# Recommendation-model tower: embedding lookups, pairwise dot products and a three-layer MLP

A Trainium2 kernel in raw Bass, and a series of changes to it. Each change is traced through the code, then its result is given.

The kernel handles 2048 samples in eight blocks of 256, each engine running its own list of steps with a `Fori` loop over blocks 1 to 6, and hand-placed semaphores order the engines against each other. GpSimd gathers 18 features row by row, while nine features of 1000 rows are looked up by one-hot matmuls against tables split into a high and a low part. TensorE transposes the gathered rows and forms a 27 by 27 matrix of dot products per sample; ScalarE copies these into `gram`, and the sync queue stores `gram` to `gram_dram` and loads the wanted pairs back into `z`. ScalarE and VectorE split `z` into `z_parts`, and the three layers for block b run inside the step of block b + 1, or after the last step for block 7. Several buffers are doubled by block parity `p`, and semaphore counts grow with the block number.

## The inputs

The reference program's inputs, by name, type and shape:

~~~text
dense_ctx: float32 [2048, 16]
ids: int32 [2048, 27]
tbl_0: float32 [12500, 128]
tbl_1: float32 [1250, 128]
tbl_2: float32 [1250, 128]
tbl_3: float32 [12500, 128]
tbl_4: float32 [12500, 128]
tbl_5: float32 [1250, 128]
tbl_6: float32 [1250, 128]
tbl_7: float32 [1000, 128]
tbl_8: float32 [1000, 128]
tbl_9: float32 [12500, 128]
tbl_10: float32 [125000, 128]
tbl_11: float32 [1250, 128]
tbl_12: float32 [12500, 128]
tbl_13: float32 [12500, 128]
tbl_14: float32 [12500, 128]
tbl_15: float32 [12500, 128]
tbl_16: float32 [1000, 128]
tbl_17: float32 [1000, 128]
tbl_18: float32 [1000, 128]
tbl_19: float32 [1000, 128]
tbl_20: float32 [1250, 128]
tbl_21: float32 [1000, 128]
tbl_22: float32 [1000, 128]
tbl_23: float32 [1250, 128]
tbl_24: float32 [1000, 128]
tbl_25: float32 [1250, 128]
tbl_26: float32 [1000, 128]
W_top1: float32 [367, 512]
b_top1: float32 [512]
W_top2: float32 [512, 256]
b_top2: float32 [256]
W_top3: float32 [256, 1]
~~~

## The kernel

This version passes the check below.

~~~python
import concourse.bass as bass
from concourse import mybir
from contextlib import ExitStack
VOCAB = [12500, 1250, 1250, 12500, 12500, 1250, 1250, 1000, 1000, 12500, 125000, 1250, 12500, 12500,
         12500, 12500, 1000, 1000, 1000, 1000, 1250, 1000, 1000, 1250, 1000, 1250, 1000]
F = len(VOCAB)
D = 128
SAMPLES = 2048
DENSE = 16
H1, H2 = 512, 256
P = 128
BLOCK = 256
BLOCKS = SAMPLES // BLOCK
HALVES = BLOCK // P
CHUNKS = 8
PICKED = [f for f in range(F) if VOCAB[f] == 1000][:9]
GATHERED = [f for f in range(F) if f not in PICKED]
ROWS = 1000 // CHUNKS
PLACES = GATHERED + PICKED
NG, NP = len(GATHERED), len(PICKED)
ROWS_T = F + NP
GROUP = 3
GROUPS = NG // GROUP
TBANKS = HALVES * GROUPS
PBANKS = (NP + 1) // 2
ONEHOTS = 4
QUADS = 4
SPAN = BLOCK // QUADS
HSPAN = P // QUADS
FILL = 16
GBANKS = BLOCK // (QUADS * FILL)
RING = (F - 1) // 2
WRAPPED = F + RING
ZCHUNKS = 3
AROWS = F // ZCHUNKS
ZROWS = AROWS * RING
DROWS = [0, 5, 11]
DFROM = [0, 0, 5]
N1, N2 = H1 // P, H2 // P
def pair_rows():
    rows = []
    for c in range(ZCHUNKS):
        for k in range(1, RING + 1):
            for a in range(c * AROWS, (c + 1) * AROWS):
                i, j = PLACES[a], PLACES[(a + k) % F]
                i, j = max(i, j), min(i, j)
                rows.append(i * (i - 1) // 2 + j)
    return rows
def row_of(place, p):
    return NP + place if p else F - 1 - place
def dlrm_tower(nc, ids_g, ids_p, tables, dense_t, w1_pairs, w1_dense, b1, w2, b2, w3, out):
    f32, f32r = mybir.dt.float32, mybir.dt.float32r
    i32, f16 = mybir.dt.int32, mybir.dt.float16
    ALU = mybir.AluOpType
    ACT = mybir.ActivationFunctionType
    ctx = ExitStack()
    with ctx:
        def sb(name, shape, dt):
            return ctx.enter_context(nc.sbuf_tensor(name, shape, dt))
        def pb(name):
            return ctx.enter_context(nc.psum_tensor(name, [P, 512], f32))
        def sem(name):
            return ctx.enter_context(nc.semaphore(name))
        idx = sb("idx", [P, 2, HALVES, NG], i32)
        emb = sb("emb", [P, 2, HALVES, NG, D], f32)
        emb_t = sb("emb_t", [P, ROWS_T, BLOCK], f32)
        parts = sb("parts", [ROWS, NP, 2, CHUNKS, D], f32r)
        ids_wide = sb("ids_wide", [ROWS, 2, 2 * BLOCK], i32)
        ids_half = sb("ids_half", [ROWS, 2, 2 * BLOCK], f16)
        row_int = sb("row_int", [P, CHUNKS], i32)
        row_no = sb("row_no", [P, CHUNKS], f32)
        onehot = sb("onehot", [ROWS, ONEHOTS, 2 * BLOCK], f32r)
        ident = sb("ident", [P, P], f32)
        gram = sb("gram", [P, F, SPAN], f32)
        z = sb("z", [P, ZCHUNKS, BLOCK], f32)
        z_parts = sb("z_parts", [P, 2, ZCHUNKS, BLOCK], f32r)
        w1_parts = sb("w1_parts", [P, 2, ZCHUNKS, H1], f32r)
        w2_parts = sb("w2_parts", [P, 2, N1, H2], f32r)
        w3_sb = sb("w3_sb", [P, N2], f32)
        b1_sb = sb("b1_sb", [P, N1], f32)
        b2_sb = sb("b2_sb", [P, N2], f32)
        hid = sb("hid", [P, 2, BLOCK], f32)
        hid1_parts = sb("hid1_parts", [P, 2, N1, BLOCK], f32r)
        y_sb = sb("y_sb", [P, BLOCKS, HALVES], f32)
        stage = emb_t[0:ROWS, NP:F].rearrange("p f s -> p (f s)")
        STAGES = (F - NP) * BLOCK // (CHUNKS * D)
        w1_stage = emb_t[:, F:ROWS_T].rearrange("p f s -> p (f s)")
        w2_stage = gram[:].rearrange("p f s -> p (f s)")
        gram_dram = nc.dram_tensor("gram_dram", (2, QUADS, 32, WRAPPED, SPAN), f32, kind="Internal").ap()
        p_turn = [pb(f"p_turn{i}") for i in range(2)]
        p_pick = [pb(f"p_pick{i}") for i in range(2)]
        p_gram = [pb(f"p_gram{i}") for i in range(2)]
        p_mlp = [pb(f"p_mlp{i}") for i in range(2)]
        table_in = [sem(f"table_in{i}") for i in range(STAGES)]
        weights_in = sem("weights_in")
        idx_in = [sem(f"idx_in{i}") for i in range(2)]
        wide_in = [sem(f"wide_in{i}") for i in range(2)]
        gathers_begun = sem("gathers_begun")
        gathered = [[[sem(f"gathered{p}{h}{g}") for g in range(GROUPS)] for h in range(HALVES)]
                    for p in range(2)]
        z_in = sem("z_in")
        ident_zeroed = sem("ident_zeroed")
        ident_made = sem("ident_made")
        rows_counted = sem("rows_counted")
        rows_known = sem("rows_known")
        gram_zeroed = sem("gram_zeroed")
        table_high = sem("table_high")
        table_split = sem("table_split")
        weight_high = sem("weight_high")
        weight_split = sem("weight_split")
        ids_halved = sem("ids_halved")
        onehot_made = sem("onehot_made")
        onehot_used = sem("onehot_used")
        picked_copied = sem("picked_copied")
        turned = sem("turned")
        turned_copied = sem("turned_copied")
        gram_done = sem("gram_done")
        gram_copied = sem("gram_copied")
        gram_stored = sem("gram_stored")
        z_high = sem("z_high")
        z_split = sem("z_split")
        sum1_done = sem("sum1_done")
        hid1_out = sem("hid1_out")
        hid1_high = sem("hid1_high")
        hid1_split = sem("hid1_split")
        sum2_done = sem("sum2_done")
        hid2_out = sem("hid2_out")
        y_done = sem("y_done")
        y_copied = sem("y_copied")
        y_stored = sem("y_stored")
        WEIGHT_LOADS = ZCHUNKS + 2 + 4
        WEIGHT_PIECES = ZCHUNKS + 1
        Z_LOADS = ZCHUNKS * QUADS + 2
        ZK = [ZROWS + d for d in DROWS]
        def before(b, p, u):
            return b - 1, 1 - p, (u + p - 1)
        def after(b, p, u):
            return b + 1, 1 - p, (u + p)
        def embeddings(p, place, n, sample, samples):
            step = row_of(1, p) - row_of(0, p)
            return bass.AP(emb_t, row_of(place, p) * BLOCK + sample,
                           [[ROWS_T * BLOCK, P], [step * BLOCK, n]] + ([[1, samples]] if samples > 1 else []))
        def is_(b, n):
            return isinstance(b, int) and b == n
        def blocks(eng, step):
            step(0, 0, 0)
            with eng.Fori(0, BLOCKS // 2 - 1) as i:
                step(i * 2 + 1, 1, i)
                step(i * 2 + 2, 0, i + 1)
            step(BLOCKS - 1, 1, BLOCKS // 2 - 1)
        def tables_of(w):
            return range(2 * w, min(2 * w + 2, NP))
        block = ctx.enter_context(nc.Block())
        @block.sync
        def _(sp):
            def load_idx(b, p):
                sp.dma_start(idx[:, p], ids_g[bass.ds(b, 1)].rearrange("o p h g -> (o p) h g"))\
                    .then_inc(idx_in[p], 16)
            def load_wide(b, p, w):
                n = len(tables_of(w))
                sp.dma_start(ids_wide[:, (p + w) % 2, 0:n * BLOCK],
                             ids_p[bass.ds(b, 1), 2 * w:2 * w + n].rearrange("o n s -> o (n s)")
                             .broadcast_to([ROWS, n * BLOCK])).then_inc(wide_in[(p + w) % 2], 16)
            def load_table(n):
                if n >= STAGES:
                    sp.wait_ge(table_split, n - STAGES + 1)
                sp.dma_start(stage[:, n % STAGES * CHUNKS * D:(n % STAGES + 1) * CHUNKS * D],
                             tables[PICKED[n]].rearrange("(p c) d -> p (c d)", c=CHUNKS))\
                    .then_inc(table_in[n % STAGES], 16)
            load_idx(0, 0)
            for w in range(PBANKS):
                if w >= 2:
                    sp.wait_ge(ids_halved, w - 1)
                load_wide(0, 0, w)
                for n in tables_of(w):
                    load_table(n)
            for c in range(ZCHUNKS):
                sp.dma_start(w1_stage[0:ZROWS, c * H1:(c + 1) * H1], w1_pairs[c * ZROWS:(c + 1) * ZROWS, :])\
                    .then_inc(weights_in, 16)
                if DROWS[c]:
                    sp.dma_start(w1_stage[ZROWS:ZK[c], c * H1:(c + 1) * H1],
                                 w1_dense[DFROM[c]:DFROM[c] + DROWS[c], :]).then_inc(weights_in, 16)
            sp.dma_start(w2_stage[:, 0:N1 * H2].rearrange("p (k n) -> p k n", k=N1),
                         w2.rearrange("(k p) n -> p k n", p=P)).then_inc(weights_in, 16)
            with nc.allow_non_contiguous_dma(reason="small vectors, one value per partition"):
                sp.dma_start(w3_sb[:], w3.rearrange("(k p) o -> p (k o)", p=P)).then_inc(weights_in, 16)
                sp.dma_start(b1_sb[:], b1.rearrange("(k p) -> p k", p=P)).then_inc(weights_in, 16)
                sp.dma_start(b2_sb[:], b2.rearrange("(k p) -> p k", p=P)).then_inc(weights_in, 16)
            for w in range(2):
                sp.wait_ge(ids_halved, PBANKS + w - 1)
                load_wide(1, 1, w)
            def step(b, p, u):
                if not is_(b, BLOCKS - 1):
                    if not is_(b, 0):
                        sp.wait_ge(turned, b * TBANKS)
                    load_idx(b + 1, 1 - p)
                    for w in range(2, PBANKS + 2):
                        sp.wait_ge(ids_halved, (b + 1) * PBANKS + (w - 1))
                        if w < PBANKS:
                            load_wide(b + 1, 1 - p, w)
                        else:
                            load_wide(b + 2, p, w - PBANKS)
                sp.wait_ge(gram_copied, (b + 1) * GBANKS)
                rows = gram_dram[p].rearrange("q a b s -> (q a) b s")
                sp.dma_start(rows[:, 0:F], gram[:]).then_inc(gram_stored, 16)
                sp.dma_start(rows[:, F:WRAPPED], gram[:, 0:RING]).then_inc(gram_stored, 16)
                sp.wait_ge(gram_stored, (b + 1) * 32)
                for c in range(ZCHUNKS):
                    for q in range(QUADS):
                        a = c * AROWS
                        at = a if p else F - 1 - a
                        step = WRAPPED if p else -WRAPPED
                        pairs = bass.AP(gram_dram.tensor,
                                        (((p * QUADS + q) * 32 + at) * WRAPPED + a + 1) * SPAN,
                                        [[SPAN, RING], [(step + 1) * SPAN, AROWS], [1, SPAN]])
                        sp.dma_start(z[0:ZROWS, c, q * SPAN:(q + 1) * SPAN], pairs).then_inc(z_in, 16)
                    if DROWS[c]:
                        sp.dma_start(z[ZROWS:ZK[c], c],
                                     dense_t[DFROM[c]:DFROM[c] + DROWS[c], bass.ds(b, 1), :]
                                     .rearrange("d o s -> d (o s)")).then_inc(z_in, 16)
            blocks(sp, step)
            for w in range(2):
                sp.wait_ge(wide_in[w], 16 * (BLOCKS * PBANKS // 2 + 1))
            sp.wait_ge(y_copied, BLOCKS + 1)
            sp.dma_start(out, y_sb[:].rearrange("p b h -> p (b h)")).then_inc(y_stored, 16)
            sp.wait_ge(y_stored, 16)
        @block.gpsimd
        def _(pool):
            pool.iota(row_int[:], pattern=[[1, CHUNKS]], base=0, channel_multiplier=CHUNKS)\
                .then_inc(rows_counted, 1)
            pool.memset(ident[:], 0.0).then_inc(ident_zeroed, 1)
            pool.wait_ge(ident_zeroed, 1)
            pool.affine_select(out=ident[:], in_=ident[:], compare_op=ALU.not_equal, fill=1.0, base=0,
                               pattern=[[-1, P]], channel_multiplier=1).then_inc(ident_made, 1)
            def step(b, p, u):
                pool.wait_ge(idx_in[p], (u + 1) * 16)
                pool.sem_inc(gathers_begun, 1)
                for h in range(HALVES):
                    for g in range(NG):
                        pool.indirect_dma_start(
                            emb[:, p, h, g], None, tables[GATHERED[g]],
                            bass.IndirectOffsetOnAxis(idx[:, p, h, g:g + 1], 0),
                        ).then_inc(gathered[p][h][g // GROUP], 16)
            blocks(pool, step)
        @block.tensor
        def _(pe):
            def turn(b, p, u, h):
                for g in range(GROUPS):
                    r = h * GROUPS + g
                    pe.wait_ge(gathered[p][h][g], (u + 1) * (16 * GROUP))
                    if not (is_(b, 0) and r < 2):
                        pe.wait_ge(turned_copied, b * TBANKS + (r - 1))
                    for k in range(GROUP):
                        last = pe.transpose(p_turn[r % 2][:, k * P:(k + 1) * P],
                                            emb[:, p, h, g * GROUP + k], ident[:])
                    last.then_inc(turned, 1)
            def grams(b, p, h):
                pe.wait_ge(turned_copied, b * TBANKS + (h + 1) * GROUPS)
                if h == 0:
                    pe.wait_ge(picked_copied, (b + 1) * PBANKS)
                for part in range(HSPAN // FILL):
                    v = h * (HSPAN // FILL) + part
                    if not (is_(b, 0) and v < 2):
                        pe.wait_ge(gram_copied, b * GBANKS + (v - 1))
                    for k in range(FILL):
                        for q in range(QUADS):
                            s = h * P + q * HSPAN + part * FILL + k
                            e = emb_t[:, 0 if p == 0 else NP:F if p == 0 else ROWS_T, s]
                            last = pe.matmul(p_gram[v % 2][32 * q:32 * q + F, k * F:(k + 1) * F],
                                             e, e, start=True, stop=True)
                    last.then_inc(gram_done, 1)
            def pick(b, p, u, w):
                if is_(b, 0):
                    pe.wait_ge(table_split, tables_of(w)[-1] + 1)
                if not (is_(b, 0) and w < 2):
                    pe.wait_ge(picked_copied, b * PBANKS + (w - 1))
                for c in range(CHUNKS):
                    pe.wait_ge(onehot_made, b * (CHUNKS * PBANKS) + (CHUNKS * w + c + 1))
                    for n in tables_of(w):
                        cols = slice(n % 2 * BLOCK, (n % 2 + 1) * BLOCK)
                        for part in range(2):
                            last = pe.matmul(p_pick[(p + w) % 2][:, cols], parts[:, n, part, c],
                                             onehot[:, c % ONEHOTS, cols],
                                             start=c == 0 and part == 0 and n % 2 == 0,
                                             stop=c == CHUNKS - 1 and part == 1, skip_group_check=True)
                    last.then_inc(onehot_used, 1)
            def layer1(b, p, u):
                pe.wait_ge(z_split, (b + 1) * ZCHUNKS)
                for n in range(N1):
                    if n == 0:
                        pe.wait_ge(y_copied, b + 1)
                    elif n >= 2:
                        pe.wait_ge(hid1_out, b * N1 + (n - 1))
                    for c in range(ZCHUNKS):
                        for wp, zp in ((0, 0), (0, 1), (1, 0)):
                            last = pe.matmul(p_mlp[n % 2][:, 0:BLOCK],
                                             w1_parts[0:ZK[c], wp, c, n * P:(n + 1) * P],
                                             z_parts[0:ZK[c], zp, c], start=c == 0 and wp == zp == 0,
                                             stop=c == ZCHUNKS - 1 and wp == 1)
                    last.then_inc(sum1_done, 1)
            def layer2(b):
                pe.wait_ge(hid1_split, (b + 1) * N1)
                for m in range(N2):
                    for n in range(N1):
                        for wp, hp in ((0, 0), (0, 1), (1, 0)):
                            last = pe.matmul(p_mlp[m][:, 0:BLOCK], w2_parts[:, wp, n, m * P:(m + 1) * P],
                                             hid1_parts[:, hp, n], start=n == 0 and wp == hp == 0,
                                             stop=n == N1 - 1 and wp == 1)
                    last.then_inc(sum2_done, 1)
            def layer3(b):
                pe.wait_ge(hid2_out, (b + 1) * N2)
                for s in range(HALVES):
                    for m in range(N2):
                        last = pe.matmul(p_mlp[0][:, s:s + 1], hid[:, m, s * P:(s + 1) * P],
                                         w3_sb[:, m:m + 1], start=m == 0, stop=m == N2 - 1)
                last.then_inc(y_done, 1)
            def step(b, p, u):
                nxt, old = after(b, p, u), before(b, p, u)
                more, has_old = not is_(b, BLOCKS - 1), not is_(b, 0)
                turn(b, p, u, 0)
                grams(b, p, 0)
                if more:
                    pick(*nxt, 0)
                if has_old:
                    layer1(*old)
                if more:
                    pick(*nxt, 1)
                if has_old:
                    layer2(old[0])
                if more:
                    pick(*nxt, 2)
                if has_old:
                    layer3(old[0])
                if more:
                    pick(*nxt, 3)
                turn(b, p, u, 1)
                if more:
                    pick(*nxt, 4)
                grams(b, p, 1)
            pe.wait_ge(ident_made, 1)
            pe.wait_ge(gram_zeroed, 1)
            for w in range(PBANKS):
                pick(0, 0, 0, w)
            pe.wait_ge(weight_split, WEIGHT_PIECES)
            blocks(pe, step)
            layer1(BLOCKS - 1, 1, 0)
            layer2(BLOCKS - 1)
            layer3(BLOCKS - 1)
        @block.scalar
        def _(act):
            def halve_ids(b, p, u, w):
                cols = slice(0, len(tables_of(w)) * BLOCK)
                s = (p + w) % 2
                act.wait_ge(wide_in[s], u * (16 * PBANKS) + 16 * ((PBANKS * p + w) // 2 + 1))
                act.activation(ids_half[:, s, cols], ids_wide[:, s, cols], ACT.Copy).then_inc(ids_halved, 1)
            def copy_picked(b, p, w):
                n = tables_of(w)
                act.wait_ge(onehot_used, b * (CHUNKS * PBANKS) + CHUNKS * (w + 1))
                act.activation(embeddings(p, NG + n[0], len(n), 0, BLOCK),
                               p_pick[(p + w) % 2][:, 0:len(n) * BLOCK].rearrange("p (n s) -> p n s", s=BLOCK),
                               ACT.Copy).then_inc(picked_copied, 1)
            def copy_turned(b, p, h):
                for g in range(GROUPS):
                    r = h * GROUPS + g
                    act.wait_ge(turned, b * TBANKS + (r + 1))
                    act.activation(embeddings(p, g * GROUP, GROUP, h * P, P),
                                   p_turn[r % 2][:, 0:GROUP * P].rearrange("p (k s) -> p k s", k=GROUP),
                                   ACT.Copy).then_inc(turned_copied, 1)
            def copy_gram(b, p, h):
                for part in range(HSPAN // FILL):
                    v = h * (HSPAN // FILL) + part
                    act.wait_ge(gram_done, b * GBANKS + (v + 1))
                    if v == 0 and not is_(b, 0):
                        act.wait_ge(gram_stored, b * 32)
                    columns = bass.AP(gram, (0 if p else F - 1) * SPAN + v * FILL,
                                      [[F * SPAN, P], [SPAN if p else -SPAN, F], [1, FILL]])
                    act.activation(columns, p_gram[v % 2][:, 0:FILL * F].rearrange("p (k f) -> p f k", f=F),
                                   ACT.Copy)\
                        .then_inc(gram_copied, 1)
            def high_of_z(b):
                act.wait_ge(z_in, (b + 1) * (16 * Z_LOADS))
                for c in range(ZCHUNKS):
                    act.activation(z_parts[0:ZK[c], 0, c], z[0:ZK[c], c], ACT.Copy).then_inc(z_high, 1)
            def layer1_out(b):
                for n in range(N1):
                    act.wait_ge(sum1_done, b * N1 + (n + 1))
                    if n >= 2:
                        act.wait_ge(hid1_split, b * N1 + (n - 1))
                    act.activation(hid[:, n % 2], p_mlp[n % 2][:, 0:BLOCK], ACT.Relu, bias=b1_sb[:, n:n + 1])\
                        .then_inc(hid1_out, 1)
                    act.wait_ge(hid1_out, b * N1 + (n + 1))
                    act.activation(hid1_parts[:, 0, n], hid[:, n % 2], ACT.Copy).then_inc(hid1_high, 1)
            def layer2_out(b):
                for m in range(N2):
                    act.wait_ge(sum2_done, b * N2 + (m + 1))
                    act.activation(hid[:, m], p_mlp[m][:, 0:BLOCK], ACT.Relu, bias=b2_sb[:, m:m + 1])\
                        .then_inc(hid2_out, 1)
            for w in range(PBANKS):
                for n in tables_of(w):
                    act.wait_ge(table_in[n % STAGES], 16 * (n // STAGES + 1))
                    act.activation(parts[:, n, 0].rearrange("p c d -> p (c d)"),
                                   stage[:, n % STAGES * CHUNKS * D:(n % STAGES + 1) * CHUNKS * D], ACT.Copy)\
                        .then_inc(table_high, 1)
                    if n == 2 * w:
                        if w >= 2:
                            copy_picked(0, 0, w - 2)
                        halve_ids(0, 0, 0, w)
            act.wait_ge(weights_in, 16 * WEIGHT_LOADS)
            for c in range(ZCHUNKS):
                act.activation(w1_parts[0:ZK[c], 0, c], w1_stage[0:ZK[c], c * H1:(c + 1) * H1], ACT.Copy)\
                    .then_inc(weight_high, 1)
            act.activation(w2_parts[:, 0].rearrange("p k n -> p (k n)"), w2_stage[:, 0:N1 * H2], ACT.Copy)\
                .then_inc(weight_high, 1)
            for w in range(PBANKS - 2, PBANKS):
                copy_picked(0, 0, w)
            act.wait_ge(table_split, NP)
            act.wait_ge(weight_split, WEIGHT_PIECES)
            def step(b, p, u):
                nxt, old = after(b, p, u), before(b, p, u)
                more, has_old = not is_(b, BLOCKS - 1), not is_(b, 0)
                if more:
                    halve_ids(*nxt, 0)
                    halve_ids(*nxt, 1)
                copy_turned(b, p, 0)
                copy_gram(b, p, 0)
                if has_old:
                    high_of_z(old[0])
                if more:
                    copy_picked(nxt[0], nxt[1], 0)
                    halve_ids(*nxt, 2)
                if has_old:
                    layer1_out(old[0])
                if more:
                    copy_picked(nxt[0], nxt[1], 1)
                    halve_ids(*nxt, 3)
                if has_old:
                    layer2_out(old[0])
                if more:
                    copy_picked(nxt[0], nxt[1], 2)
                    halve_ids(*nxt, 4)
                    copy_picked(nxt[0], nxt[1], 3)
                copy_turned(b, p, 1)
                if more:
                    copy_picked(nxt[0], nxt[1], 4)
                copy_gram(b, p, 1)
            blocks(act, step)
            high_of_z(BLOCKS - 1)
            layer1_out(BLOCKS - 1)
            layer2_out(BLOCKS - 1)
        @block.vector
        def _(dve):
            def make(b, p, w, chunks):
                cols = slice(0, len(tables_of(w)) * BLOCK)
                if chunks[0] == 0:
                    dve.wait_ge(ids_halved, b * PBANKS + (w + 1))
                for c in chunks:
                    if not (is_(b, 0) and w == 0 and c < ONEHOTS):
                        dve.wait_ge(onehot_used, b * (CHUNKS * PBANKS) + (CHUNKS * w + c - ONEHOTS + 1))
                    dve.tensor_scalar(onehot[:, c % ONEHOTS, cols], ids_half[:, (p + w) % 2, cols],
                                      row_no[0:ROWS, c:c + 1], None, ALU.is_equal).then_inc(onehot_made, 1)
            early, late = range(0, ONEHOTS), range(ONEHOTS, CHUNKS)
            def low_of_z(b):
                dve.wait_ge(z_high, (b + 1) * ZCHUNKS)
                for c in range(ZCHUNKS):
                    dve.tensor_tensor(z_parts[0:ZK[c], 1, c], z[0:ZK[c], c],
                                      z_parts[0:ZK[c], 0, c].bitcast(f32), ALU.subtract).then_inc(z_split, 1)
            def low_of_hid1(b):
                for n in range(N1):
                    dve.wait_ge(hid1_high, b * N1 + (n + 1))
                    dve.tensor_tensor(hid1_parts[:, 1, n], hid[:, n % 2], hid1_parts[:, 0, n].bitcast(f32),
                                      ALU.subtract).then_inc(hid1_split, 1)
            def copy_y(b):
                dve.wait_ge(y_done, b + 1)
                dve.tensor_copy(y_sb[:, bass.ds(b, 1)].rearrange("p o h -> p (o h)"),
                                p_mlp[0][:, 0:HALVES]).then_inc(y_copied, 1)
            dve.memset(y_sb[:], 0.0).then_inc(y_copied, 1)
            dve.memset(p_gram[0][:], 0.0)
            dve.memset(p_gram[1][:], 0.0).then_inc(gram_zeroed, 1)
            dve.wait_ge(rows_counted, 1)
            dve.tensor_copy(row_no[:], row_int[:]).then_inc(rows_known, 1)
            dve.wait_ge(rows_known, 1)
            for w in range(PBANKS):
                for n in tables_of(w):
                    dve.wait_ge(table_high, n + 1)
                    dve.tensor_tensor(parts[:, n, 1].rearrange("p c d -> p (c d)"),
                                      stage[:, n % STAGES * CHUNKS * D:(n % STAGES + 1) * CHUNKS * D],
                                      parts[:, n, 0].rearrange("p c d -> p (c d)").bitcast(f32),
                                      ALU.subtract).then_inc(table_split, 1)
                make(0, 0, w, range(CHUNKS))
            dve.wait_ge(weight_high, WEIGHT_PIECES)
            for c in range(ZCHUNKS):
                dve.tensor_tensor(w1_parts[0:ZK[c], 1, c], w1_stage[0:ZK[c], c * H1:(c + 1) * H1],
                                  w1_parts[0:ZK[c], 0, c].bitcast(f32), ALU.subtract).then_inc(weight_split, 1)
            dve.tensor_tensor(w2_parts[:, 1].rearrange("p k n -> p (k n)"), w2_stage[:, 0:N1 * H2],
                              w2_parts[:, 0].rearrange("p k n -> p (k n)").bitcast(f32),
                              ALU.subtract).then_inc(weight_split, 1)
            def step(b, p, u):
                (n, np_, _), old = after(b, p, u), before(b, p, u)
                more, has_old = not is_(b, BLOCKS - 1), not is_(b, 0)
                if more:
                    make(n, np_, 0, early)
                if has_old:
                    low_of_z(old[0])
                if more:
                    make(n, np_, 0, late)
                    make(n, np_, 1, early)
                if has_old:
                    low_of_hid1(old[0])
                if more:
                    make(n, np_, 1, late)
                    make(n, np_, 2, range(CHUNKS))
                    make(n, np_, 3, early)
                if has_old:
                    copy_y(old[0])
                if more:
                    make(n, np_, 3, late)
                    make(n, np_, 4, range(CHUNKS))
            blocks(dve, step)
            low_of_z(BLOCKS - 1)
            low_of_hid1(BLOCKS - 1)
            copy_y(BLOCKS - 1)
def kernel(**inputs):
    import numpy as _np
    import concourse.bacc as _bacc
    from concourse import mybir as _mybir
    from concourse.bass_utils import run_bass_kernel_spmd as _run
    nc = _bacc.Bacc("TRN2", target_bir_lowering=False, num_devices=1)
    given = {n: _np.asarray(a) for n, a in inputs.items()}
    ids = given["ids"]
    laid = {
        "ids_g": ids[:, GATHERED].reshape(BLOCKS, HALVES, P, NG).transpose(0, 2, 1, 3),
        "ids_p": _np.concatenate([ids[:, PICKED], _np.zeros((BLOCK, NP), ids.dtype)])
        .reshape(BLOCKS + 1, BLOCK, NP).transpose(0, 2, 1),
        "dense_t": given["dense_ctx"].reshape(BLOCKS, HALVES, QUADS, HSPAN, DENSE)
        .transpose(4, 0, 2, 1, 3).reshape(DENSE, BLOCKS, BLOCK),
        "w1_pairs": given["W_top1"][pair_rows()],
        "w1_dense": given["W_top1"][F * (F - 1) // 2:],
        "b1": given["b_top1"], "w2": given["W_top2"], "b2": given["b_top2"], "w3": given["W_top3"],
    }
    laid |= {f"tbl_{f}": given[f"tbl_{f}"] for f in range(F)}
    arrays, ap = {}, {}
    for name, a in laid.items():
        a = _np.ascontiguousarray(a)
        arrays[f"in_{name}"] = a
        ap[name] = nc.dram_tensor(f"in_{name}", a.shape, _mybir.dt.from_np(a.dtype), kind="ExternalInput").ap()
    out = nc.dram_tensor("out_y", (P, BLOCKS * HALVES), _mybir.dt.float32, kind="ExternalOutput").ap()
    dlrm_tower(nc, ap["ids_g"], ap["ids_p"], [ap[f"tbl_{f}"] for f in range(F)], ap["dense_t"],
               ap["w1_pairs"], ap["w1_dense"], ap["b1"], ap["w2"], ap["b2"], ap["w3"], out)
    y = _run(nc, [arrays], core_ids=[0]).results[0]["out_y"]
    y = y.reshape(QUADS // HALVES, HALVES, HSPAN, BLOCKS, HALVES).transpose(3, 1, 4, 0, 2)
    return _np.ascontiguousarray(y.reshape(SAMPLES, 1))
~~~

## The check

Each version is built for the chip and then run in the instruction-level simulator with its race detector on. The run must end, and the outputs must be finite and agree with the reference within bounds. A version can fail by a data race (a PSUM bank conflict among them), a semaphore race, a deadlock, NaN or inf, wrong values, a read of memory that it has not written, or a refusal by the build. The simulator fills memory that was never written with NaN and refuses most reads of bytes that still belong to an earlier tile.

## Change 1, to the kernel above

~~~diff
--- before.py
+++ after.py
@@ -39,12 +39,11 @@
 N1, N2 = H1 // P, H2 // P
 def pair_rows():
     rows = []
-    for c in range(ZCHUNKS):
+    for a in range(F):
         for k in range(1, RING + 1):
-            for a in range(c * AROWS, (c + 1) * AROWS):
-                i, j = PLACES[a], PLACES[(a + k) % F]
-                i, j = max(i, j), min(i, j)
-                rows.append(i * (i - 1) // 2 + j)
+            i, j = PLACES[a], PLACES[(a + k) % F]
+            i, j = max(i, j), min(i, j)
+            rows.append(i * (i - 1) // 2 + j)
     return rows
 def row_of(place, p):
     return NP + place if p else F - 1 - place
@@ -205,6 +204,8 @@
                 sp.dma_start(rows[:, 0:F], gram[:]).then_inc(gram_stored, 16)
                 sp.dma_start(rows[:, F:WRAPPED], gram[:, 0:RING]).then_inc(gram_stored, 16)
                 sp.wait_ge(gram_stored, (b + 1) * 32)
+                if not is_(b, 0):
+                    sp.wait_ge(z_split, b * ZCHUNKS)
                 for c in range(ZCHUNKS):
                     for q in range(QUADS):
                         a = c * AROWS
@@ -212,15 +213,13 @@
                         step = WRAPPED if p else -WRAPPED
                         pairs = bass.AP(gram_dram.tensor,
                                         (((p * QUADS + q) * 32 + at) * WRAPPED + a + 1) * SPAN,
-                                        [[SPAN, RING], [(step + 1) * SPAN, AROWS], [1, SPAN]])
+                                        [[(step + 1) * SPAN, AROWS], [SPAN, RING], [1, SPAN]])
                         sp.dma_start(z[0:ZROWS, c, q * SPAN:(q + 1) * SPAN], pairs).then_inc(z_in, 16)
                     if DROWS[c]:
                         sp.dma_start(z[ZROWS:ZK[c], c],
                                      dense_t[DFROM[c]:DFROM[c] + DROWS[c], bass.ds(b, 1), :]
                                      .rearrange("d o s -> d (o s)")).then_inc(z_in, 16)
             blocks(sp, step)
-            for w in range(2):
-                sp.wait_ge(wide_in[w], 16 * (BLOCKS * PBANKS // 2 + 1))
             sp.wait_ge(y_copied, BLOCKS + 1)
             sp.dma_start(out, y_sb[:].rearrange("p b h -> p (b h)")).then_inc(y_stored, 16)
             sp.wait_ge(y_stored, 16)
~~~

The change makes the place the outer loop in `pair_rows` and the outer dimension in `pairs`, adds a `z_split` wait before the `z` loads, and drops the closing `wide_in` waits. Two things are to be checked: whether the rows of `w1_pairs` and `z` follow one order in every chunk, and whether every `load_wide` transfer is properly accounted for when the kernel ends without those waits.

The new `pair_rows` puts place `a` with offset `k` at row 13 * a + k - 1, so chunk c owns places 9c to 9c + 8 in 117 rows. The new `pairs` has `AROWS` outside `RING`, which lays the rows of `z` out the same way. The two orders agree.

Each `wide_in` receives 21 loads, or 336. The last two are the padding block's `load_wide(b + 2, p, w - PBANKS)` calls in the step of block 6. The largest waits in `halve_ids`, block 7 with w of 3 and 4, ask for 3 * 80 + 80 = 320. With the closing waits gone, no wait in the kernel counts the `wide_in` increments of those two transfers, so the kernel can end without anything having waited for those increments.

The build comes before any run. For `p` of 0, `step` is -40, so the leading pair of `pairs` is [-39 * 64, 9], a backward walk through `gram_dram`. The compiler takes a backward step through DRAM in a later dimension but not in dimension 0. The first `z` load of block 0 already has this shape, so the build refuses it.

Verdict: the build refuses it.

Result: the version was refused by the build.

~~~text
ValueError: I-103: neuron-cc cannot compile the DMA traced at kernel.py:217. Its source access pattern on gram_dram is [[-2496, 9], [64, 13], [1, 64]] ([step, count] in elements, after Bass reshaped it to match the other side), starting at element 66624. Dim 0 has a step of -2496, and only a later dim may step backwards through DRAM. Issue one DMA for each step of dim 0, or copy in forward order and reorder afterwards (a matmul with a flipped identity reverses the partitions of finite values).
  line 548, in kernel: y = _run(nc, [arrays], core_ids=[0]).results[0]["out_y"]
~~~

## Change 2, to the kernel above

~~~diff
--- before.py
+++ after.py
@@ -379,6 +379,8 @@
                         .then_inc(gram_copied, 1)
             def high_of_z(b):
                 act.wait_ge(z_in, (b + 1) * (16 * Z_LOADS))
+                if is_(b, BLOCKS - 1):
+                    act.wait_ge(sum1_done, b * N1)
                 for c in range(ZCHUNKS):
                     act.activation(z_parts[0:ZK[c], 0, c], z[0:ZK[c], c], ACT.Copy).then_inc(z_high, 1)
             def layer1_out(b):
~~~

The change makes `high_of_z` wait on `sum1_done` before it writes `z_parts` for the last block. Two things are to be checked: whether `sum1_done` reaches `b * N1` without needing anything the scalar queue issues after that wait, and whether in the other blocks `layer1` has finished reading `z_parts` before `high_of_z` overwrites it.

Inside `blocks`, `high_of_z` receives `old[0]`, which is a loop expression or 6, so the new wait belongs only to the closing `high_of_z(BLOCKS - 1)` and asks for 7 * 4 = 28. `layer1(*old)` runs in steps 1 to 7, for blocks 0 to 6, and adds `N1` = 4 each time: 28. For block 6 it needs `z_split` at 21, `y_copied` at 7 and `hid1_out` up to 26. The scalar queue's share of that, up to `high_of_z` and `layer1_out` of block 6, stands before the wait. That `layer1_out` has even waited for `sum1_done` at 6 * 4 + 4 = 28 itself.

In the other blocks, `layer1_out` of block b - 1 lies on the scalar queue between the two `high_of_z` calls. Its wait for n = 3 asks for 4b. The increment rides on the last of nine matmuls per n, and the Trainium skill's page "TensorE: Matmul & The Clock Gate" states that MATMULs complete in program order. At 4b every read of the old `z_parts` is over. `low_of_z` writes its plane only after the new `z_high`.

Verdict: it passes the check.

Result: the version passed the check.

## Change 3, to the kernel above

~~~diff
--- before.py
+++ after.py
@@ -205,6 +205,8 @@
                 sp.dma_start(rows[:, 0:F], gram[:]).then_inc(gram_stored, 16)
                 sp.dma_start(rows[:, F:WRAPPED], gram[:, 0:RING]).then_inc(gram_stored, 16)
                 sp.wait_ge(gram_stored, (b + 1) * 32)
+                if not is_(b, 0):
+                    sp.wait_ge(z_split, b * ZCHUNKS)
                 for c in range(ZCHUNKS):
                     for q in range(QUADS):
                         a = c * AROWS
~~~

The change makes the sync queue wait on `z_split` before it loads `z` in every block except the first. Two things are to be checked: whether `z_split` can reach `b * ZCHUNKS` without needing the loads queued behind the wait, and whether that count means both `high_of_z` and `low_of_z` have finished reading the previous block's `z`.

In step b the sync queue first passes `sp.wait_ge(gram_copied, (b + 1) * GBANKS)`. Its last increment comes from `copy_gram(b, p, 1)`, which needs `grams(b, p, 1)` on TensorE. In TensorE's step that call follows `layer1(*old)`, whose `pe.wait_ge(z_split, (b + 1) * ZCHUNKS)`, called with b - 1, asks for 3b. So `z_split` has reached 3b before the sync queue comes to the new wait. The chain behind the 3b is `low_of_z` of block b - 1, then `z_high` at 3b, then `z_in` at b * 16 * 14, and those loads were issued in steps 0 to b - 1, ahead of the wait.

A `low_of_z` call adds 3, one for each finished subtraction that reads a chunk of `z`. The increments of block b cannot be among the 3b, since they need `z_in` at (b + 1) * 224 and so the loads behind the wait. The count therefore covers every `low_of_z` read of blocks 0 to b - 1. Each of those calls had waited for `z_high`, which `high_of_z` raises when its own reads of `z` are done. Both readers have finished when the new loads start.

Verdict: it passes the check.

Result: the version passed the check.

## Change 4, to the kernel above

~~~diff
--- before.py
+++ after.py
@@ -212,7 +212,7 @@
                         step = WRAPPED if p else -WRAPPED
                         pairs = bass.AP(gram_dram.tensor,
                                         (((p * QUADS + q) * 32 + at) * WRAPPED + a + 1) * SPAN,
-                                        [[SPAN, RING], [(step + 1) * SPAN, AROWS], [1, SPAN]])
+                                        [[(step + 1) * SPAN, AROWS], [SPAN, RING], [1, SPAN]])
                         sp.dma_start(z[0:ZROWS, c, q * SPAN:(q + 1) * SPAN], pairs).then_inc(z_in, 16)
                     if DROWS[c]:
                         sp.dma_start(z[ZROWS:ZK[c], c],
~~~

The change swaps the two outer dimensions of the `pairs` access pattern, so each load from `gram_dram` steps through the ring offset inside the place. Two things are to be checked: whether the swapped pattern still names only elements of `gram_dram` that the two stores have written, and whether the rows of `z` meet the rows of `w1_pairs` in the order `pair_rows` gives.

Swapping two dimensions leaves the set of elements unchanged. Place `a` meets columns `a` + 1 to `a` + 13, so columns run from 1 to 26 + 13 = 39, and rows stay within 0 to 26 of the 32 in each quad. The two stores write columns 0 to 26 and 27 to 39 of all 128 rows, and `sp.wait_ge(gram_stored, (b + 1) * 32)` stands before the loads. Every element named has been written.

Within a chunk `pair_rows` runs `k` outside `a`, so row 1 of `w1_pairs` is place 1 with place 2. The swapped pattern runs the offset inside the place, so row 1 of `z` is place 0 with place 2. Products would meet the wrong weights, which gives wrong values.

That fault needs a run, and the build comes first. For `p` of 0, `step` is -40, so dimension 0 of `pairs` becomes (-40 + 1) * 64 elements, nine times: a leading dimension that walks backwards through `gram_dram`. The compiler takes a negative DRAM step only in a later dimension. `step(0, 0, 0)` issues such a load, so the kernel is refused.

Verdict: the build refuses it.

Result: the version was refused by the build.

~~~text
ValueError: I-103: neuron-cc cannot compile the DMA traced at kernel.py:216. Its source access pattern on gram_dram is [[-2496, 9], [64, 13], [1, 64]] ([step, count] in elements, after Bass reshaped it to match the other side), starting at element 66624. Dim 0 has a step of -2496, and only a later dim may step backwards through DRAM. Issue one DMA for each step of dim 0, or copy in forward order and reorder afterwards (a matmul with a flipped identity reverses the partitions of finite values).
  line 549, in kernel: y = _run(nc, [arrays], core_ids=[0]).results[0]["out_y"]
~~~
